# A change to a kernel

A Trainium2 kernel in Tile. Each change is traced through the code before it is run; then its result is given, and at the end why.

## The inputs

The reference program's inputs, by name, type and shape:

~~~text
x: float32 [4, 256, 256]
ctx_2048: float32 [4, 1601, 256]
pos_BxS2: int32 [4, 1601]
itok_BxS_4096_4607: int32 [4, 256]
mask_BxS2_bk0: bool [4, 1601]
L0_attn_qn_g: float32 [256]
L0_attn_qn_b: float32 [256]
L0_attn_kvn_g: float32 [256]
L0_attn_kvn_b: float32 [256]
L0_attn_Wq: float32 [256, 256]
L0_attn_bq: float32 [256]
L0_attn_Wkv: float32 [256, 512]
L0_attn_bkv: float32 [512]
L0_attn_Wo: float32 [256, 256]
L0_attn_bo: float32 [256]
L0_attn_ln_g: float32 [16]
L0_attn_ln_b: float32 [16]
L0_ffn_w_fc: float32 [1024, 256]
L0_ffn_w_proj: float32 [256, 1024]
L1_attn_norm_scale: float32 [256]
L1_attn_conv_w: float32 [256, 1, 4]
L1_attn_conv_b: float32 [256]
L1_attn_in_proj_w: float32 [768, 256]
L1_attn_dt_bias: float32 [256]
L1_attn_head_mix: float32 [16, 16]
L1_attn_out_proj_w: float32 [256, 256]
L1_xattn_Wq: float32 [2048, 256]
L1_xattn_Wk: float32 [512, 256]
L1_xattn_Wv: float32 [512, 256]
L1_xattn_Wo: float32 [256, 2048]
L1_xattn_q_norm_w: float32 [128]
L1_xattn_k_norm_w: float32 [128]
L1_ffn_w_gate: float32 [256, 8]
L1_ffn_wi_0: float32 [8, 256, 128]
L1_ffn_wi_1: float32 [8, 256, 128]
L1_ffn_wo: float32 [8, 128, 256]
~~~

## The kernel

This version passes the check below. Parts that the changes do not touch are left out, as marked.

~~~python
import math
from contextlib import ExitStack
import numpy as np
import concourse.bass as bass
import concourse.tile as tile
from concourse import mybir
from concourse._compat import with_exitstack
F32 = mybir.dt.float32
I32 = mybir.dt.int32
ENGINES = (mybir.EngineType.PE, mybir.EngineType.DVE, mybir.EngineType.Activation, mybir.EngineType.Pool)
U8 = mybir.dt.uint8
BF16 = mybir.dt.bfloat16
AF = mybir.ActivationFunctionType
ALU = mybir.AluOpType
AX = mybir.AxisListType
PSUM = bass.MemoryType.PSUM
P = 128
B, S, D = 4, 256, 256
S2 = 1601
S2P = 1664
NC2 = 13
NKEY = S + S2
NCH = 15
NS = 12
H0, HD0 = 16, 16
NKV, REP, HD1 = 4, 4, 128
FF = 1024
NA = 3
NDB = 3
NROPE = 3
TERN = 20
SIDE = 24
SIDEN = 4
RATE = 1
START = (0, 2, 8, 14)
NE, ME = 8, 128
NEG = -1.0e30
SCALE1 = float(np.float32(1.0) / np.sqrt(HD1).astype(np.float32))
QCLIP = 128.0 - 1e-6
PI_LO = 3.1415925
ROUND = 12582912.0
TWO_PI = (6.28125, 1.9340515e-3, 1.2556275e-6)
def _constants():
    f = np.float32
    p = np.arange(P)
    c = {}
    c["ident"] = np.eye(P, dtype=f)
    c["tri"] = np.where(p[None, :] <= p[:, None], 0.0, NEG).astype(f)
    c["par"] = (p[:, None] // HD0 % 2 == np.arange(2)[None, :]).astype(f)
    def interleaved(ang):
        cos, sin = np.cos(ang.astype(np.float64)), np.sin(ang.astype(np.float64))
        return np.repeat(cos, 2, 1), np.stack([-sin, sin], -1).reshape(len(ang), -1)
    def halves(ang):
        cos, sin = np.cos(ang.astype(np.float64)), np.sin(ang.astype(np.float64))
        return np.concatenate([cos, cos], 1), np.concatenate([-sin, sin], 1)
    t = np.arange(S, dtype=f)[:, None]
    freq0 = (np.arange(0, HD0, 2, dtype=f) / f(HD0)) * np.log(f(30000.0))
    freq1 = f(1.0) / f(10000.0) ** (np.arange(0, 16, 2, dtype=f) / f(16))
    for n, (cc, ss) in (("r0", interleaved(t * freq0[None])), ("r1", halves(t * freq1[None]))):
        for m, a in (("c", cc), ("s", ss)):
            c[n + m] = a.astype(f).reshape(2, P, 16).transpose(1, 0, 2).reshape(P, 32)
    c["ones"] = np.ones((P, P), f)
    freq2 = 1.0 / 10000.0 ** (np.arange(0, HD1, 2) / HD1)
    c["invf"] = np.broadcast_to(freq2.astype(f)[None], (P, 64))
    ch = p // 32
    same = ch[:, None] == ch[None, :]
    c["cum"] = (same & (p[:, None] <= p[None, :])).astype(f)
    c["first"] = (same & (p[:, None] % 32 == 0)).astype(f)
    last = p % 32 == 31
    k8 = np.arange(8)
    selc = [(last[:, None] & (4 * j + ch[:, None] <= k8[None])) for j in range(2)]
    sell = [(last[:, None] & (4 * j + ch[:, None] == k8[None])) for j in range(2)]
    c["selcum"] = np.stack(selc, 1).astype(f).reshape(P, 16)
    c["sellast"] = np.stack(sell, 1).astype(f).reshape(P, 16)
    c["selstab"] = np.broadcast_to((p == 31)[:, None], (P, 8)).astype(f)
    sx = np.zeros((P, 8), f)
    sx[:8] = k8[:, None] < k8[None]
    c["strict8"] = sx
    ex = np.zeros((P, 2, P), f)
    for j in range(2):
        ex[:8, j] = k8[:, None] == 4 * j + ch[None]
    c["expand"] = ex.reshape(P, 2 * P)
    c["dmask"] = (p[:, None] % 16 == np.arange(16)[None]).astype(f)
    c["iota8"] = np.broadcast_to((k8 - 8.0)[None], (P, 8)).astype(f)
    at, off = {}, 0
    for n, a in c.items():
        at[n] = (off, a.shape[1])
        off += a.shape[1]
    return np.ascontiguousarray(np.concatenate(list(c.values()), 1), dtype=f), at
_COLS = ("qg", "qb", "kg", "kb", "ns", "cb", "w0", "w1", "w2", "w3")
_ROWS = {"bqkv": (0, 768), "bo": (768, 256), "dtb": (1024, 256), "qnw": (1280, 128), "knw": (1408, 128)}
NROW = 1536
@with_exitstack
def decoder_kernel(ctx: ExitStack, tc: tile.TileContext, at, t, out):
    nc = tc.nc
    V, A, G, T = nc.vector, nc.scalar, nc.gpsimd, nc.tensor
    const = ctx.enter_context(tc.tile_pool(name="const", bufs=1))
    small = ctx.enter_context(tc.tile_pool(name="small", bufs=2))
    wk = ctx.enter_context(tc.tile_pool(name="wk", bufs=1))
    fr = ctx.enter_context(tc.tile_pool(name="fr", bufs=1))
    psa = ctx.enter_context(tc.tile_pool(name="psa", bufs=1, space=PSUM))
    twos = ExitStack()
    pst = [twos.enter_context(tc.tile_pool(name="pst", bufs=1, space=PSUM))]
    psb = []
    count = [0]
    ring = [0]
    def uid():
        count[0] += 1
        return count[0]
    def p1(name):
        ring[0] += 1
        if psb and ring[0] % 3 == 0:
            return psb[0].tile([P, 512], F32, tag="one", name=name, bufs=2)
        return psa.tile([P, 512], F32, tag="one", name=name, bufs=4)
    def p2(name):
        if pst:
            w = pst[0].tile([P, 1024], F32, tag="two", name=name, bufs=2)
            return w, [w[:, 0:512], w[:, 512:1024]]
        return None, [p1(name + "l"), p1(name + "h")]
    def bank(tag, name):
        return psb[0].tile([P, 512], F32, tag=tag, name=name) if psb else p1(name)
    def second_part():
        twos.close()
        pst.clear()
        psb.append(ctx.enter_context(tc.tile_pool(name="psb", bufs=1, space=PSUM)))
    def fa(b, name, dt=F32):
        return fr.tile([P, 512], dt, tag=f"a{b}", name=name, bufs=NA)
    def fb(b, name):
        return fr.tile([P, 1024], F32, tag=f"b{b}", name=name, bufs=4)
    def db(name):
        return wk.tile([P, 1024], F32, tag="db", name=name, bufs=NDB)
    def sm(shape, tag, name, bufs=2, dt=F32):
        return small.tile(shape, dt, tag=tag, name=name, bufs=bufs)
    xs = [const.tile([P, 2, D], F32, tag=f"x{b}", name=f"x{b}") for b in range(B)]
    def load_x(b):
        nc.sync.dma_start(out=xs[b], in_=t["x"][b].rearrange("(j p) d -> p j d", p=P))
    n_const = t["consts"].shape[1]
    cst = const.tile([P, n_const], F32, tag="cst", name="cst")
    soon = at["ones"][0]
    def load_consts(lo, hi):
        nc.scalar.dma_start(out=cst[:, lo:hi], in_=t["consts"][:, lo:hi])
    load_x(0)
    load_consts(0, soon)
    def cc(name):
        o, n = at[name]
        return cst[:, o : o + n]
    ident = cc("ident")
    cols = const.tile([P, 22], F32, tag="cols", name="cols")
    nc.scalar.dma_start(out=cols, in_=t["cols"])
    def col(name, c):
        k = 2 * _COLS.index(name) + c
        return cols[:, k : k + 1]
    lng, lnb = cols[:, 20:21], cols[:, 21:22]
    qln = const.tile([P, 2, 2], F32, tag="qln", name="qln")
    nhalf = const.tile([P, 4], F32, tag="nhalf", name="nhalf")
    V.memset(nhalf, -0.5)
    hpi = const.tile([P, 1], F32, tag="hpi", name="hpi")
    V.memset(hpi, math.pi / 2)
    def row(r, name):
        o, n = _ROWS[name]
        nc.scalar.dma_start(out=r[:, 0:n], in_=t["rows"][:, o : o + n].to_broadcast([P, n]))
        return r[:, 0:n]
    def weight(w, name, k0, k1, n0, n1, eng=None):
        c, n = (k1 - k0) // P, n1 - n0
        w = w[:, 0 : c * n].rearrange("p (c n) -> p c n", c=c)
        (eng or nc.sync).dma_start(out=w, in_=t[name][k0:k1, n0:n1].rearrange("(c p) n -> p c n", p=P))
        return w
    def moments(xb, nm):
        mv = sm([P, 2, 2], "mv", f"mv_{nm}")
        for j in range(2):
            st = sm([P, 6], "bnst", f"st_{nm}{j}")
            V.bn_stats(st, xb[:, j, :])
            V.bn_aggr(mv[:, j, :], st)
        return mv
    def rsqrt(v, eps, nm, n=2):
        e = sm([P, n], f"rse{n}", f"rse_{nm}")
        V.tensor_scalar(e, v, eps, 1e-30, ALU.add, ALU.max)
        r = sm([P, n], f"rsr{n}", f"rsr_{nm}")
        G.tensor_tensor(r, e, nhalf[:, :n], ALU.pow)
        return r
    def newton(v, nm, n):
        r = sm([P, n], f"nr{n}", f"nr_{nm}")
        ri = r.bitcast(I32)
        V.tensor_scalar(ri, v.bitcast(I32), 1, None, ALU.logical_shift_right)
        V.tensor_scalar(ri, ri, -1.0, float(0x5F3759DF), ALU.mult, ALU.add)
        q = sm([P, n], f"nq{n}", f"nq_{nm}")
        for _ in range(3):
            V.tensor_mul(q, r, r)
            V.scalar_tensor_tensor(q, v, -0.5, q, ALU.mult, ALU.mult)
            V.scalar_tensor_tensor(r, q, 1.5, r, ALU.add, ALU.mult)
        return r
    def twice_normed(mv, eps2, nm):
        arg = sm([P, 4], "arg", f"arg_{nm}")
        V.tensor_scalar(arg[:, 0:2], mv[:, :, 1], 1.0 + eps2, 1e-5 * eps2, ALU.mult, ALU.add)
        V.tensor_scalar(arg[:, 2:4], mv[:, :, 1], 1e-5, None, ALU.add)
        return rsqrt(arg, 0.0, nm, n=4)
    def centred(xh, xb, mv, r):
        xh = xh.rearrange("p (j d) -> p j d", j=2)
        nm = sm([P, 2], "nmr", f"nmr{uid()}", 4)
        V.scalar_tensor_tensor(nm, mv[:, :, 0], -1.0, r[:, 0:2], ALU.mult, ALU.mult)
        for j in range(2):
            A.activation(xh[:, j, :], xb[:, j, :], AF.Identity, bias=nm[:, j : j + 1], scale=r[:, j : j + 1])
        return xh
    def to_features(xh, nm):
        tp = p1(f"tp_{nm}")
        for c in range(2):
            for j in range(2):
                T.transpose(tp[:, c * 256 + j * P : c * 256 + (j + 1) * P], xh[:, j, c * P : (c + 1) * P], ident)
        return tp
    def w512(tag, name):
        return fr.tile([P, 512], F32, tag=tag, name=name, bufs=2 if tag == "ropu" else NROPE)
    def fw(name, k, n, eng, tag):
        n0 = (k // P) * n
        w = w512(tag, name) if n0 == 512 else fr.tile([P, n0], F32, tag=tag, name=name)
        return weight(w, name, 0, k, 0, n, eng)
    wqkv = fw("wqkv", D, 768, nc.sync, "w1")
    rows = fr.tile([P, 1280], F32, tag="w2", name="rows")
# ... lines 218 to 222 left out
    load_consts(soon, n_const)
    wo0 = fw("wo0", D, D, nc.sync, "rope")
    qnw, knw = (row(const.tile([P, HD1], F32, tag=n, name=n), n) for n in ("qnw", "knw"))
    identb = fr.tile([P, P], BF16, tag="identb", name="identb")
    G.tensor_copy(identb, ident)
    trib = fr.tile([P, 3, P], BF16, tag="trib", name="trib")
    G.memset(trib[:, 1, :], 0.0)
    for i in (0, 2):
        G.tensor_copy(trib[:, i, :], cc("tri"))
    gam = []
    kron = w512("ropu", "kron").rearrange("p (c n) -> p c n", c=2)
    def shared_weights():
        for w in (first_weights["wfc"], first_weights["wpj"]):
# ... lines 236 to 241 left out
            gw = fr.tile([P, 1], F32, tag=nm, name=nm)
# ... lines 243 to 255 left out
        hmr = fr.tile([P, 2, 16], F32, tag="hmr", name="hmr")
# ... lines 257 to 263 left out
    def self_attention(b):
# ... lines 265 to 273 left out
        nrm = sm([P, 2], "nrm", f"nrm{b}")
        V.scalar_tensor_tensor(nrm, var, math.sqrt(D) * HD0 ** -0.25, rr[:, 2:4], ALU.mult, ALU.mult)
        n2 = sm([P, 2], "n2", f"n2{b}")
        V.tensor_mul(n2, nrm, nrm)
# ... lines 278 to 314 left out
        for j in range(2):
# ... lines 316 to 318 left out
            for e in range(2):
                (G if b else V).tensor_tensor(
                    t25[:, :, :, e], q5[:, :, :, 1 - e], rs[:, j, None, :, e].to_broadcast([P, 32, 8]), ALU.mult
                )
        yield
        V.tensor_add(t1, t1, t2)
        t13 = t1.rearrange("p (h d) -> p h d", d=HD0)
        mean = sm([P, 64], "hmean", f"hm{b}")
        V.tensor_reduce(mean, t13, AX.X, ALU.add)
        V.tensor_scalar(mean, mean, 1.0 / HD0, None, ALU.mult)
        V.tensor_sub(t13, t13, mean[:, :, None].to_broadcast([P, 64, HD0]))
        yield
        A.activation(t2, t1, AF.Square)
        ss = sm([P, 2, 32], "hss", f"hss{b}")
        V.tensor_reduce(ss, t2.rearrange("p (j h d) -> p j h d", j=2, d=HD0), AX.X, ALU.add)
        for j in range(2):
            V.tensor_scalar(ss[:, j, :], ss[:, j, :], n2[:, j : j + 1], 1e-5, ALU.mult, ALU.add)
        fac = newton(ss.rearrange("p j h -> p (j h)"), f"hf{b}", 64).rearrange("p (j h) -> p j h", j=2)
        for j in range(2):
            V.tensor_scalar(fac[:, j, :], fac[:, j, :], nrm[:, j : j + 1], None, ALU.mult)
# ... lines 339 to 342 left out
        if b == 0:
            for e in range(2):
                V.tensor_scalar(
                    qln[:, e, :], cols[:, 20:22], 1.0 / math.sqrt(HD0), cc("par")[:, e : e + 1], ALU.mult, ALU.mult
                )
        tq = to_features(qkn[:, :, 0:256], f"q{b}")
# ... lines 349 to 353 left out
        A.activation(kT, tk, AF.Identity, bias=lnb, scale=lng)
# ... lines 355 to 357 left out
        for c in range(2):
            for e in range(2):
                nm = f"{b}{c}{e}"
                mx = sm([P, 2, 4], "mx4", f"mx{nm}", 4)
                sums = sm([P, 2, 4], "sums", f"sum{nm}", 4)
                scs, es = [], []
                for u in range(2):
# ... lines 365 to 391 left out
                for u in range(2):
                    tp = p1(f"tpp{nm}{u}")
                    for h in range(2):
                        for j in range(2):
                            T.transpose(tp[:, (2 * h + j) * P : (2 * h + j + 1) * P], es[u][:, h, j * P : (j + 1) * P], ident)
                    A.copy(pT[:, 2 * u : 2 * u + 2, :].rearrange("p h t -> p (h t)"), tp)
                tp = p1(f"tpq{nm}")
                for u in range(2):
                    for h in range(2):
                        T.transpose(tp[:, (2 * u + h) * P : (2 * u + h + 1) * P], es[u][:, h, 256:384], ident)
                for u in range(2):
                    src = tp[:, 2 * u * P : 2 * (u + 1) * P].rearrange("p (h t) -> p h t", h=2)
                    V.tensor_copy(es[u][:, :, 384:512], src)
                yield
                po = p1(f"po{nm}")
# ... lines 407 to 418 left out
                for j in range(2):
                    T.transpose(tb[:, j * P : (j + 1) * P], oT[:, j * P : (j + 1) * P], ident)
                for j in range(2):
                    V.tensor_mul(
# ... lines 423 to 441 left out
    def memory_attention(b):
# ... lines 443 to 452 left out
        pm = p1(f"xpm{b}")
        T.transpose(pm[:, 0:NC2], mf, ident[0:NC2, 0:NC2])
        T.matmul(pm[:, 64:65], lhsT=cc("ones")[0:NC2, :], rhs=cnt, start=True, stop=True)
        mb = sm([P, NC2], "mb", f"mb{b}")
# ... lines 457 to 467 left out
        yield
        ss = []
        for i in range(4):
            n = 4 if i < 3 else 1
            r = P if i < 3 else last
            w = 512 if i < 3 else last
            cT = db(f"xcT{b}{i}")[:, 0 : 2 * w].rearrange("p (c n) -> p c n", c=2)
            nc.sync.dma_start(out=cT, in_=t["ctxT"][b][:, i * 512 : i * 512 + w].rearrange("(c p) n -> p c n", p=P))
            sc = [h[:, k * 256 : k * 256 + 256] for h in p2(f"xsc{b}{i}")[1] for k in range(2)]
            for k in range(n):
                for c in range(2):
                    T.matmul(sc[k][0:r, :], lhsT=cT[:, c, k * P : k * P + r], rhs=hT[:, c, :], start=c == 0, stop=c == 1)
            s = fb(b, f"xs{b}{i}").rearrange("p (k q) -> p k q", k=4) if i < 3 else fa(b, f"xs{b}{i}")[:, None, 0:S]
            for k in range(n):
                A.activation(s[0:r, k, :], sc[k][0:r, :], AF.Identity, bias=mb[0:r, 4 * i + k : 4 * i + k + 1])
            ss.append(s)
            yield
        acc = fb(b, f"xacc{b}").rearrange("p (k q) -> p k q", k=4)
        V.tensor_tensor(acc, ss[0], ss[1], ALU.max)
        V.tensor_tensor(acc, acc, ss[2], ALU.max)
        V.tensor_tensor(acc[0:last, 0, :], acc[0:last, 0, :], ss[3][0:last, 0, :], ALU.max)
        V.tensor_tensor(acc[:, 0:2, :], acc[:, 0:2, :], acc[:, 2:4, :], ALU.max)
        V.tensor_tensor(acc[:, 0, :], acc[:, 0, :], acc[:, 1, :], ALU.max)
        yield
        tm = p1(f"xtm{b}")
        for j in range(2):
            T.transpose(tm[:, j * P : (j + 1) * P], acc[:, 0, j * P : (j + 1) * P], ident)
        mq = sm([P, 2], "xmq", f"xmq{b}")
        V.tensor_reduce(mq, tm[:, 0:S].rearrange("p (j k) -> p j k", j=2), AX.X, ALU.max)
        bc = bank("bc", f"xbc{b}")
        for j in range(2):
            T.transpose(bc[:, j * P : (j + 1) * P], mq[:, j : j + 1].to_broadcast([P, P]), ident)
        yield
        for i, s in enumerate(ss):
            n = 4 if i < 3 else 1
            r = P if i < 3 else last
            s = s[0:r, 0:n, :]
            V.tensor_tensor(s, s, bc[0:r, None, 0:S].to_broadcast([r, n, S]), ALU.subtract)
            A.activation(s, s, AF.Exp, scale=1.0 / math.sqrt(D))
            if i == 1:
                G.tensor_tensor(acc, ss[0], ss[1], ALU.add)
            elif i > 1:
                G.tensor_tensor(acc[0:r, 0:n, :], acc[0:r, 0:n, :], s, ALU.add)
            yield
        G.tensor_tensor(acc[:, 0:2, :], acc[:, 0:2, :], acc[:, 2:4, :], ALU.add)
        G.tensor_tensor(acc[:, 0, :], acc[:, 0, :], acc[:, 1, :], ALU.add)
        po = bank("po", f"xpo{b}")
        for i in range(4):
            n = 4 if i < 3 else 1
            r = P if i < 3 else last
            ct = db(f"xct{b}{i}")[:, 0 : n * D].rearrange("p (c d) -> p c d", c=n)
            nc.sync.dma_start(
                out=ct[0:r], in_=t["ctx"][b, i * 512 : i * 512 + (n - 1) * P + r].rearrange("(c p) d -> p c d", p=r)
            )
            for k in range(n):
                for j in range(2):
                    T.matmul(
                        po[:, j * D : j * D + D], lhsT=ss[i][0:r, k, j * P : (j + 1) * P], rhs=ct[0:r, k, :],
                        start=i == k == 0 and j == 0, stop=i == 3, skip_group_check=True,
                    )
            yield
        ts = p1(f"xts{b}")
        for j in range(2):
            T.transpose(ts[:, j * P : (j + 1) * P], acc[:, 0, j * P : (j + 1) * P], ident)
        s1 = sm([P, 2], "s1", f"xs1{b}")
        V.tensor_reduce(s1, ts[:, 0:S].rearrange("p (j k) -> p j k", j=2), AX.X, ALU.add)
        V.reciprocal(s1, s1)
        V.tensor_scalar(s1, s1, ok, None, ALU.mult)
# ... lines 536 to 538 left out
    def quantised(xn, nm):
        g = sm([P, 1], "qg", f"qg{nm}")
        V.tensor_reduce(g, xn, AX.X, ALU.max, apply_absolute_value=True)
        V.tensor_scalar(g, g, QCLIP / 128.0, None, ALU.mult)
        ng = sm([P, 1], "qng", f"qng{nm}")
        V.tensor_scalar(ng, g, -1.0, None, ALU.mult)
        V.tensor_scalar(xn, xn, g, ng, ALU.min, ALU.max)
    def feed_forward(b):
# ... lines 547 to 560 left out
        for j in range(2):
# ... lines 562 to 569 left out
            if whole is not None:
                A.activation(h, whole, AF.Gelu, scale=gam[0])
            else:
                for f in range(2):
                    A.activation(h[:, f * 512 : (f + 1) * 512], ph[f], AF.Gelu, scale=gam[0])
            hs.append(h)
            yield
        for j in range(2):
# ... lines 578 to 592 left out
            for f in range(2):
                tp = p1(f"ftp{b}{j}{f}")
                for i in range(4):
                    k = 4 * f + i
                    T.transpose(tp[:, i * P : (i + 1) * P], h[:, k * P : (k + 1) * P], ident)
                A.copy(hT[:, 4 * f : 4 * f + 4, :].rearrange("p c t -> p (c t)"), tp)
            yield
# ... lines 600 to 604 left out
    def recurrence(b):
        xb = xs[b]
        xf = xb.rearrange("p j d -> p (j d)")
        mv = moments(xb, f"ss{b}")
        rr = twice_normed(mv, 1e-6, f"ss{b}")
        r1 = rr[:, 2:4]
        yield
# ... lines 612 to 617 left out
        yield
        tp = to_features(xh, f"ss{b}")
        xpc = fb(b, f"xpc{b}")
        xp = xpc[:, 0:512].rearrange("p (c t) -> p c t", c=2)
# ... lines 622 to 648 left out
        A.activation(gate, pgt, AF.Tanh, scale=0.5)
# ... lines 650 to 654 left out
        pf = p2(f"pf{b}")[1]
# ... lines 656 to 672 left out
        A.activation(dt, dt, AF.Ln, bias=1.0)
# ... lines 674 to 678 left out
        T.matmul(pc, lhsT=cc("cum"), rhs=dtf, start=True, stop=True)
# ... lines 680 to 683 left out
        T.matmul(p0, lhsT=cc("first"), rhs=dtf, start=True, stop=True)
        e, ls = el[:, 0:512], el[:, 512:1024]
        V.tensor_add(ls, lg, p0)
        A.activation(e, ls, AF.Exp, scale=-1.0)
# ... lines 688 to 690 left out
        T.matmul(pu, lhsT=cc("cum"), rhs=e, start=True, stop=True)
# ... lines 692 to 711 left out
        A.activation(en, ncd, AF.Exp, scale=-1.0)
# ... lines 713 to 748 left out
    def ea(name):
        return fa(2, name)
    def experts(b):
        xb = xs[b]
        wgt = sm([P, 2, NE], "wgt", f"wgt{b}", 1)
# ... lines 754 to 778 left out
            oh = sm(s8, f"oh{k}", f"oh{b}{k}", 1)
            V.tensor_tensor(oh, lg, m[:, :, None].to_broadcast(s8), ALU.is_equal)
            V.tensor_mul(oh, oh, iota)
            ix = sm([P, 2], "ix", f"ix{b}{k}", 1)
            V.tensor_reduce(ix, oh, AX.X, ALU.min)
            V.tensor_tensor(oh, iota, ix[:, :, None].to_broadcast(s8), ALU.is_equal)
            if k == 0:
                V.scalar_tensor_tensor(lg, oh, NEG, lg, ALU.mult, ALU.add)
            tops.append(m)
            hots.append(oh)
        w2 = sm([P, 2], "w2", f"w2{b}", 1)
        V.tensor_sub(w2, tops[1], tops[0])
        A.activation(w2, w2, AF.Exp)
        yield
        w1 = sm([P, 2], "w1", f"w1{b}", 1)
        V.tensor_scalar(w1, w2, 1.0, None, ALU.add)
        V.reciprocal(w1, w1)
        V.tensor_scalar(w1, w1, 0.5, None, ALU.mult)
        V.tensor_mul(w2, w2, w1)
        gts = sm(s8, "gts", f"gts{b}", 1)
        V.tensor_mul(gts, hots[0], w1[:, :, None].to_broadcast(s8))
        V.tensor_mul(hots[1], hots[1], w2[:, :, None].to_broadcast(s8))
        V.tensor_add(gts, gts, hots[1])
        yield
        for e2 in range(0, NE, 2):
            wi = db(f"wi{b}{e2}").rearrange("p (i c n) -> p i c n", i=2, c=2)
            for i, name in enumerate(("wi0", "wi1")):
                nc.sync.dma_start(
                    out=wi[:, i], in_=t[name][:, e2 * ME : (e2 + 2) * ME].rearrange("(c p) n -> p c n", p=P)
                )
            we = weight(fa(3, f"we{b}{e2}"), "woe", e2 * ME, (e2 + 2) * ME, 0, D)
            for f in range(2):
                e = e2 + f
                ph = p1(f"mph{b}{e}")
                for i in range(2):
                    for c in range(2):
                        T.matmul(
                            ph[:, i * 256 : i * 256 + 256], lhsT=wi[:, i, c, f * ME : (f + 1) * ME], rhs=yT[:, c, :],
                            start=c == 0, stop=c == 1,
                        )
                it = ea(f"it{b}{e}")[:, 0:256]
                A.activation(it, ph[:, 0:256], AF.Tanh, scale=0.5)
                V.scalar_tensor_tensor(it, it, 1.0, ph[:, 0:256], ALU.add, ALU.mult)
                V.tensor_mul(it, it, ph[:, 256:512])
                yield
                pe = p1(f"mpe{b}{e}")
                for j in range(2):
                    T.matmul(pe[:, j * 256 : j * 256 + 256], lhsT=it[:, j * P : (j + 1) * P], rhs=we[:, f, :], start=True, stop=True)
                for j in range(2):
                    V.scalar_tensor_tensor(
                        xb[:, j, :], pe[:, j * 256 : j * 256 + 256], gts[:, j, e : e + 1], xb[:, j, :], ALU.mult, ALU.add
                    )
                yield
        nc.sync.dma_start(out=out[b].rearrange("(j p) d -> p j d", p=P), in_=xb)
        yield
    def before(b):
        for stage in (self_attention, memory_attention, feed_forward, recurrence):
            yield from stage(b)
            if stage is self_attention:
                yield "attended"
    scored = [0]
    def s_tile(name):
        scored[0] += 1
        return fb(1 + (scored[0] - 1) % NS // 4, name).rearrange("p (i n) -> p i n", i=2)
    def run(gen):
        for _ in gen:
            pass
    bt = {}
    gt = {}
    NPAIR = 8
    LAST = NKEY - 14 * P
    def angles(b):
        d = bt.setdefault(b, {})
        pi = wk.tile([P, NCH], I32, tag="pi", name=f"pi{b}")
        nc.sync.dma_start(out=pi, in_=t["pos"][b])
        pf = wk.tile([P, NCH], F32, tag="pf", name=f"pf{b}")
        V.tensor_copy(pf, pi)
        sh = [P, NCH, 64]
        ang, sn = (
            fr.tile([P, 960], F32, tag=n, name=f"{n}{b}")[:, 0 : NCH * 64].rearrange(
                "p (a b) -> p a b", a=NCH
            )
            for n in ("ang", "sn")
        )
        V.tensor_mul(ang, pf[:, :, None].to_broadcast(sh), cc("invf")[:, None, :].to_broadcast(sh))
        yield
        V.tensor_scalar(sn, ang, 1.0 / (2 * math.pi), ROUND, ALU.mult, ALU.add)
        yield
        V.tensor_scalar(sn, sn, ROUND, None, ALU.subtract)
        yield
        for c in TWO_PI:
            V.scalar_tensor_tensor(ang, sn, -c, ang, ALU.mult, ALU.add)
            yield
        V.tensor_scalar(ang, ang, PI_LO, -PI_LO, ALU.min, ALU.max)
        yield
        A.activation(sn, ang, AF.Sin)
        A.activation(ang, ang, AF.Abs)
        A.activation(ang, ang, AF.Sin, bias=hpi, scale=-1.0)
        d["angles"] = (ang, sn)
        yield
    def tables(b, only="kq"):
        d = bt[b]
        ang, sn = d["angles"]
        for nm, n, w in (("k", NCH, knw), ("q", 2, qnw)):
            if nm not in only:
                continue
            tb = [P, n, 64]
            ctab = wk.tile([P, n, HD1], F32, tag=f"c{nm}", name=f"ctab{nm}{b}")
            stab = wk.tile([P, n, HD1], F32, tag=f"s{nm}", name=f"stab{nm}{b}")
            wlo, whi = w[:, None, 0:64].to_broadcast(tb), w[:, None, 64:128].to_broadcast(tb)
            d[nm] = (ctab, stab)
            V.tensor_mul(ctab[:, :, 0:64], ang[:, 0:n, :], wlo)
            V.tensor_mul(ctab[:, :, 64:128], ang[:, 0:n, :], whi)
            yield
            V.scalar_tensor_tensor(stab[:, :, 0:64], sn[:, 0:n, :], -1.0, whi, ALU.mult, ALU.mult)
            V.tensor_mul(stab[:, :, 64:128], sn[:, 0:n, :], wlo)
            yield
    def normed_tokens(b):
        mv = moments(xs[b], f"xb{b}")
        r1 = rsqrt(mv[:, :, 1], 1e-5, f"xb{b}")
        bt[b]["centred"] = lambda: centred(fa(0, f"bxh{b}"), xs[b], mv, r1)
    def token_features(b):
        tp = to_features(bt[b]["xh"], f"xb{b}")
        yT = fa(0, f"yTb{b}")
        A.copy(yT, tp)
        bt[b]["yT"] = yT.rearrange("p (c t) -> p c t", c=2)
    def rope_tiles(nm):
        sq = fr.tile([P, 4, HD1], F32, tag="sqr", name=f"sq{nm}")
        return sq, *(w512(t, f"{t}{nm}").rearrange("p (h d) -> p h d", h=4) for t in ("rope", "ropu"))
    def rotate(src, ctab, stab, sq, r, u):
        A.activation(sq, src, AF.Square)
        V.tensor_mul(r, src, ctab)
        V.tensor_mul(u[:, :, 0:64], src[:, :, 64:128], stab[:, :, 0:64])
        V.tensor_mul(u[:, :, 64:128], src[:, :, 0:64], stab[:, :, 64:128])
    def factor(sq, r, u, n, nm, mean, eps, rn):
        G.tensor_tensor(r[:, 0:n, :], r[:, 0:n, :], u[:, 0:n, :], ALU.add)
        ss = sm([P, 4], "ss4", f"ss{nm}", 4)
        V.tensor_reduce(ss[:, 0:n], sq[:, 0:n, :], AX.X, ALU.add)
        V.tensor_scalar(ss[:, 0:n], ss[:, 0:n], mean, eps, ALU.mult, ALU.add)
        G.tensor_tensor(rn, ss[:, 0:n], nhalf[:, 0:n], ALU.pow)
    def normed(r, rn, n):
        for q in range(n):
            A.activation(r[:, q, :], r[:, q, :], AF.Copy, scale=rn[:, q : q + 1])
    def odd(tag, name):
        return fr.tile([P, 2 * FF], F32, tag=tag, name=name)
    def tiles(b, g):
        if (b, g) not in gt:
            gt[b, g] = {
                "kT": odd("w3", f"kTb{b}{g}") if g % 2 else wk.tile([P, NKEY], F32, tag="kT", name=f"kTb{b}{g}"),
                "v": (
                    odd("w4", f"vb{b}{g}")[:, 0 : NCH * HD1] if g % 2 else wk.tile([P, NCH * HD1], F32, tag="v", name=f"vb{b}{g}")
                ).rearrange("p (c d) -> p c d", c=NCH),
                "kn": sm([P, NCH], f"kn{g % 2}", f"kn{b}{g}", 1),
                "wkv": weight(
                    wk.tile([P, 512], F32, tag="wkv", name=f"wkv{b}{g}", bufs=2), "wkv1", 0, D, g * 256, (g + 1) * 256
                ),
            }
        return gt[b, g]
    def prep_q(b, g, j):
        d, e = bt[b], tiles(b, g)
        if j == 0:
            e["wq"] = weight(
                fb(0, f"wq{b}{g}"), "wq1", 0, D, g * 512, (g + 1) * 512
            )
            e["qT"] = fb(0, f"qTb{b}{g}").rearrange("p (h t) -> p h t", h=4)
        nm = f"q{b}{g}{j}"
        pq = p1(f"p{nm}")
        for c in range(2):
            T.matmul(pq, lhsT=d["yT"][:, c, j * P : (j + 1) * P], rhs=e["wq"][:, c, :], start=c == 0, stop=c == 1)
        ctab, stab = (a[:, j : j + 1, :].to_broadcast([P, 4, HD1]) for a in d["q"])
        rn = sm([P, 4], "rn4", f"rn{nm}", 4)
        sq, r, u = rope_tiles(nm)
        rotate(pq.rearrange("p (h d) -> p h d", h=4), ctab, stab, sq, r, u)
        factor(sq, r, u, 4, nm, 1.0, HD1 * 1e-6, rn)
        yield
        normed(r, rn, 4)
        yield
        tp = p1(f"tp{nm}")
        for h in range(4):
            T.transpose(tp[:, h * P : (h + 1) * P], r[:, h, :], ident)
        A.copy(e["qT"][:, :, j * P : (j + 1) * P], tp.rearrange("p (h t) -> p h t", h=4))
    def load_wo(b, g):
        w = fr.tile([P, 1280 if g % 2 else 1536], F32, tag=f"w{1 + g % 2}", name=f"wo{b}{g}")
        gt[b, g]["wo"] = weight(w, "wo1", g * 512, (g + 1) * 512, 0, D)
    def prep_kv(b, g, i):
        d, e = bt[b], tiles(b, g)
        nm = f"k{b}{g}{i}"
        n = min(4, NCH - 4 * i)
        k0 = max(0, 4 * i - 2)
        w = (4 * i + n - 2 - k0) * P
        cT = db(f"cT{nm}")[:, 0 : 2 * w].rearrange("p (c n) -> p c n", c=2)
        nc.sync.dma_start(out=cT, in_=t["ctxT"][b][:, k0 * P : k0 * P + w].rearrange("(c p) n -> p c n", p=P))
        sq, r, u = rope_tiles(nm)
        for h in range(0, n, 2):
            m = min(2, n - h)
            pk = p1(f"p{nm}{h}").rearrange("p (c n) -> p c n", c=2)
            for q in range(m):
                k = 4 * i + h + q
                for c in range(2):
                    o = (k - 2 - k0) * P
                    src = d["yT"][:, c, k * P : (k + 1) * P] if k < 2 else cT[:, c, o : o + P]
                    T.matmul(pk[:, q, :], lhsT=src, rhs=e["wkv"][:, c, :], start=c == 0, stop=c == 1)
            ctab, stab = (a[:, 4 * i + h : 4 * i + h + m, :] for a in d["k"])
            rotate(pk[:, 0:m, 0:HD1], ctab, stab, *(a[:, h : h + m, :] for a in (sq, r, u)))
            A.copy(e["v"][:, 4 * i + h : 4 * i + h + m, :], pk[:, 0:m, HD1:256])
        factor(sq, r, u, n, nm, 1.0 / HD1, 1e-6, e["kn"][:, 4 * i : 4 * i + n])
        yield
        tp = p1(f"tp{nm}")
        for q in range(n):
            T.transpose(tp[:, q * P : (q + 1) * P], r[:, q, :], ident)
        w = min(512, NKEY - 512 * i)
        A.copy(e["kT"][:, 512 * i : 512 * i + w], tp[:, 0:w])
    def before_head(b, g):
        if g == 0:
            if b == 0:
                yield from angles(b)
            yield from tables(b)
        late = None
        for i in (1, 2, 3):
            gen = prep_kv(b, g, i)
            next(gen)
            yield
            if late:
                run(late)
                yield
            late = gen
        run(late)
        yield "context"
        late = None
        if g == 0:
            normed_tokens(b)
            bt[b]["xh"] = bt[b]["centred"]()
            yield
            token_features(b)
        for gen in (prep_q(b, g, 0), prep_q(b, g, 1), prep_kv(b, g, 0)):
            next(gen)
            yield
            if late:
                run(late)
                yield
            late = gen
        run(late)
    class Pair:
        def __init__(self, b, g, h):
            self.b, self.g, self.h, self.nm = b, g, h, f"{b}{g}{h}"
            self.s = []
            self.rows = [P] * (NPAIR - 1) + [LAST]
            self.wide = [2] * (NPAIR - 1) + [1]
        def score(self, c):
            e = gt[self.b, self.g]
            q = e["qT"][:, self.h : self.h + 2, :].rearrange("p h t -> p (h t)")
            n, w = self.rows[c], self.wide[c]
            s = s_tile(f"s{self.nm}{c}")
            self.s.append(s)
            if c == 0:
                self.acc = fa(0, f"acc{self.nm}")
            for i in range(w):
                k = 2 * c + i
                pc = p1(f"bsc{self.nm}{k}")
                T.matmul(pc[0:n, :], lhsT=e["kT"][:, k * P : k * P + n], rhs=q, start=True, stop=True)
                A.activation(s[0:n, i, :], pc[0:n, :], AF.Copy, scale=e["kn"][0:n, k : k + 1])
                if k == 0:
                    V.tensor_scalar(self.acc, pc, e["kn"][:, 0:1], None, ALU.mult)
                else:
                    V.scalar_tensor_tensor(self.acc[0:n, :], pc[0:n, :], e["kn"][0:n, k : k + 1], self.acc[0:n, :], ALU.mult, ALU.max)
        def maximum(self):
            nm, acc = self.nm, self.acc
            tm = p1(f"tm{nm}")
            for i in range(4):
                T.transpose(tm[:, i * P : (i + 1) * P], acc[:, i * P : (i + 1) * P], ident)
            mq = sm([P, 4], "mq", f"mq{nm}")
            V.tensor_reduce(mq, tm.rearrange("p (i k) -> p i k", i=4), AX.X, ALU.max)
            yield
            self.bc = bank("bc", f"bc{nm}")
            for i in range(4):
                T.transpose(self.bc[:, i * P : (i + 1) * P], mq[:, i : i + 1].to_broadcast([P, P]), ident)
        def exponential(self, c):
            n, w, s = self.rows[c], self.wide[c], self.s[c]
            V.tensor_tensor(
                s[0:n, 0:w, :], s[0:n, 0:w, :], self.bc[0:n, None, :].to_broadcast([n, w, 512]), ALU.subtract
            )
            A.activation(s[0:n, 0:w, :], s[0:n, 0:w, :], AF.Exp)
            if c == 1:
                self.sum = fr.tile([P, 2, 512], F32, tag="sum", name=f"sum{self.nm}")
                G.tensor_tensor(self.sum, self.s[0], s, ALU.add)
            elif c > 1:
                G.tensor_tensor(self.sum[0:n, 0:w, :], self.sum[0:n, 0:w, :], s[0:n, 0:w, :], ALU.add)
        def weigh(self, c):
            e = gt[self.b, self.g]
            if c == 0:
                self.po = bank("po", f"bpo{self.nm}")
            n = self.rows[c]
            for i in range(self.wide[c]):
                k = 2 * c + i
                T.matmul(self.po, lhsT=e["v"][0:n, k, :], rhs=self.s[c][0:n, i, :], start=k == 0, stop=k == NCH - 1)
        def finish(self):
            b, g, nm = self.b, self.g, self.nm
            e, su = gt[b, g], self.sum
            G.tensor_tensor(su[:, 0, :], su[:, 0, :], su[:, 1, :], ALU.add)
            aT = fa(1, f"aT{nm}")
            e[self.h] = aT
            A.copy(aT, self.po)
            yield
            ts = p1(f"ts{nm}")
            for i in range(4):
                T.transpose(ts[:, i * P : (i + 1) * P], su[:, 0, i * P : (i + 1) * P], ident)
            rs = sm([P, 4], "rs", f"rs{nm}")
            V.tensor_reduce(rs, ts.rearrange("p (i k) -> p i k", i=4), AX.X, ALU.add)
            V.reciprocal(rs, rs)
            yield
            rb = p1(f"rb{nm}")
            for i in range(4):
                T.transpose(rb[:, i * P : (i + 1) * P], rs[:, i : i + 1].to_broadcast([P, P]), ident)
            V.tensor_mul(aT, aT, rb)
            yield
            if self.h == 2:
                pw = p1(f"bpw{b}{g}")
                for j in range(2):
                    for h in range(4):
                        o = (h % 2) * 256 + j * P
                        T.matmul(
                            pw[:, j * 256 : j * 256 + 256], lhsT=e[h - h % 2][:, o : o + P], rhs=e["wo"][:, h, :],
                            start=h == 0, stop=h == 3,
                        )
                xf = xs[b].rearrange("p j d -> p (j d)")
                V.tensor_add(xf, xf, pw)
    heads = [(b, g) for b in range(B) for g in range(NKV)]
    pairs = [Pair(b, g, h) for b, g in heads for h in (0, 2)]
    QA, KA, HB, HC = (3, 7), (11, 13, 15, 17), 3, 6
    DE, DW = 10, 11
    places, taken = {}, set()
    STEPS = NPAIR * len(pairs) + DW + 5
    def put(place, gen, last=False, bank=False):
        while bank and place in taken:
            place += 1
        if bank:
            taken.add(place)
        places.setdefault(place, []).append((gen, last))
        return place
    def loader(b, g):
        load_wo(b, g)
        yield
    def tokens(b):
        normed_tokens(b)
        yield
        bt[b]["xh"] = bt[b]["centred"]()
        yield
        token_features(b)
        yield
    for n, pair in enumerate(pairs):
        e = NPAIR * n + NPAIR - 1
        gen = pair.maximum()
        put(2 * e + 2, gen, bank=True)
        put(2 * e + 5, gen, True)
        e += DW
        gen = pair.finish()
        put(2 * e + 1, gen)
        put(2 * e + 4, gen, bank=True)
        put(2 * e + 7, gen, pair.h == 0, bank=True)
        if pair.h:
            put(2 * e + 10, gen, True, bank=True)
    for k, (b, g) in enumerate(heads):
        base = 32 * (k - 1)
        if k:
            if g == 0:
                gen = angles(b)
                for i in range(9):
                    put(base - 81 + 6 * i, gen, i == 8)
                gen = tokens(b)
                for i, o in enumerate((-8, -6, -3)):
                    put(base + o, gen, i == 2, i == 2)
                for o, n in ((-5, "q"), (-3, "q"), (7, "k"), (11, "k")):
                    gen = tables(b, n) if o in (-5, 7) else gen
                    put(base + o, gen, o in (-3, 11))
            for f, when in ((prep_q, QA), (prep_kv, KA)):
                for i, o in enumerate(when):
                    gen = f(b, g, i)
                    spot = put(base + 2 * o, gen, bank=f is prep_q)
                    if f is prep_q:
                        put(spot + HB, gen)
                    put(spot + HC, gen, True, True)
        gen = loader(b, g)
        put(base + 60, gen, True)
    for b in range(B - 1):
        gen = experts(b)
        spot = 2 * (64 * (b + 1) + 17)
        for i in range(23):
            spot = put(spot, gen, i == 22, i not in (0, 1, 2, 5, 6)) + (5 if i > 6 else 3)
    def others(place):
        for gen, last in places.pop(place, ()):
            if last:
                run(gen)
            else:
                next(gen)
    def steps():
        for s in range(STEPS):
            n, c = divmod(s, NPAIR)
            m, i = divmod(s - DE, NPAIR)
            if 0 <= m < len(pairs):
                pairs[m].exponential(i)
            if n < len(pairs):
                pairs[n].score(c)
            others(2 * s)
            m, i = divmod(s - DW, NPAIR)
# ... lines 1183 to 1186 left out
    def behind(gen, end=None):
# ... lines 1188 to 1193 left out
        for i in ins[n:]:
            if i.engine in ENGINES and i.engine in latest:
                tc.add_manual_dep(
# ... lines 1197 to 1206 left out
    while not all(through):
        for b, gen in enumerate(gens):
            if tick >= START[b] and not through[b]:
                stage = (behind if b and tick < START[b] + 2 else next)(gen, "through")
                through[b] = stage == "through"
                if stage == "attended" and b == B - 1:
                    win = fw("win", D, 768, nc.sync, "w1")
                    wout = fw("wout", D, D, nc.sync, "rope")
                    second_part()
        if tick == 4:
# ... lines 1217 to 1220 left out
        if through[0] and psb:
            if said != "first":
                said = next(first, "first")
            else:
                for _ in range(RATE):
                    if step < 8 and through[1 + step // 4]:
                        step = next(work) + 1
        elif tick >= SIDE and tick % SIDEN == 0 and said != "context":
            said = behind(first)
        tick += 1
# ... lines 1231 to 1234 left out
def kernel(**inputs):
# ... lines 1236 to 1238 left out
    consts, at = _constants()
# ... lines 1240 to 1245 left out
    def two(a):
        return a.reshape(2, P).T
    conv = i["L1_attn_conv_w"].reshape(D, 4)
    cols = [
        two(i["L0_attn_qn_g"]), two(i["L0_attn_qn_b"]), two(i["L0_attn_kvn_g"]), two(i["L0_attn_kvn_b"]),
        two(i["L1_attn_norm_scale"]), two(i["L1_attn_conv_b"]), *(two(conv[:, k]) for k in range(4)),
        np.tile(i["L0_attn_ln_g"], 8)[:, None], np.tile(i["L0_attn_ln_b"], 8)[:, None],
# ... lines 1253 to 1255 left out
    ]
    kv = np.stack([i["L1_xattn_Wk"].reshape(NKV, HD1, D), i["L1_xattn_Wv"].reshape(NKV, HD1, D)], 1)
    hm = np.repeat(i["L1_attn_head_mix"], 16, 0).reshape(2, P, 16).transpose(1, 0, 2)
    arrays = {
# ... lines 1260 to 1273 left out
        "hmrep": hm,
        "wkv1": kv.reshape(2 * NKV * HD1, D).T,
        "wq1": i["L1_xattn_Wq"].T,
        "wo1": i["L1_xattn_Wo"].T,
# ... lines 1278 to 1284 left out
    for name, a in arrays.items():
        a = np.ascontiguousarray(a)
        feed[f"in_{name}"] = a
        aps[name] = nc.dram_tensor(f"in_{name}", a.shape, mybir.dt.from_np(a.dtype), kind="ExternalInput").ap()
    out = nc.dram_tensor("out", (B, S, D), F32, kind="ExternalOutput").ap()
# ... lines 1290 to 1294 left out
~~~

## The check

Each version is built for the chip and then run in the instruction-level simulator with its race detector on. The run must end, and the outputs must be finite and agree with the reference within bounds. A version can fail by a data race, a semaphore race, a deadlock, NaN or inf, wrong values, a read of memory that it has not written, or a refusal by the build. The simulator fills memory that was never written with NaN and refuses most reads of bytes that still belong to an earlier tile. Tile gives a tile its slot at its first write; tiles of one tag take their slots in the order in which the code first writes them, while other ready work may be reordered; a deadlock over slots is found when the kernel is built.

## Change 1, to the kernel above

~~~diff
--- before.py
+++ after.py
@@ -32,7 +32,7 @@
 SIDE = 24
 SIDEN = 4
 RATE = 1
-START = (0, 2, 8, 14)
+START = (0,1,2,8)
 NE, ME = 8, 128
 NEG = -1.0e30
 SCALE1 = float(np.float32(1.0) / np.sqrt(HD1).astype(np.float32))
~~~

### Trace

1. The diff has one hunk. `START` goes from (0, 2, 8, 14) to (0, 1, 2, 8). It is read only in the tick loop, at `tick >= START[b]` and `tick < START[b] + 2`. It changes the trace order of the four `before(b)` generators, and with it the first-write order of shared tags such as PSUM "one" and "two", "db", small tags, and "bc"/"po" after `second_part()`. No shape, engine or size changes.

2. Relative lags. Old: b1 is 2 behind b0, b2 is 8, b3 is 14 (b3 minus b1 is 12, b3 minus b2 is 6). New: 1, 2, 8 (b3 minus b1 is 7, b3 minus b2 is 6). Batches 0, 1 and 2 now run one tick apart. The calls to `behind` fall on ticks 1-2 for b1, 2-3 for b2 and 8-9 for b3.

3. Python order against `if tick == 4:`. The body of that block (in lines 1217 to 1220) is left out, as are most of `shared_weights` and `behind`. By tick 4, b0 has taken 5 steps in both versions. b1 has now taken 4 and b2 has taken 3, both fewer than b0. Anything made at tick 4 is needed no earlier by a follower than by b0, so no name is read earlier than before.

4. `qln` is written only under `if b == 0:`. In each tick the loop visits b0 first, and b0 starts at tick 0. Batch b reaches that segment at b0's tick plus START[b], which is later. The write is traced before any read.

5. Do the per-batch tags see more pressure? `fa` and `fb` use tags `a{b}` (3 slots) and `b{b}` (4 slots), private during `before`. `work` borrows them under `through[1 + step // 4]`, a flag and not a tick. `first` borrows `fa(0)` and `fb(0)` after "context", under `through[0] and psb`. These gates move along with the schedule.

6. Small tags held across a yield. Can three batches one tick apart exhaust a two-slot tag?
`nrm` and `n2` come from `sm([P, 2], "nrm", ...)` and `sm([P, 2], "n2", ...)`, with default `bufs=2` and a tag shared by all batches. Both are written by VectorE at the head of `self_attention`. `n2` is last read in `V.tensor_scalar(ss[:, j, :], ss[:, j, :], n2[:, j : j + 1], ...)` and `nrm` in the `fac` scaling. At least two printed yields lie between write and read: the one after the `t25` products and the one after `V.tensor_sub(t13, ...)`. Lines 278 to 314 are left out and can only add yields.

7. Ticks, with w the segment of the write and L ≥ 2 the segments to the last read.
Old: b0 holds slot 0 over w to w+L, b1 holds slot 1 over w+2 to w+2+L, and b2 writes at w+8. That fits for L ≤ 8.
New: b0 holds over w to w+L, b1 over w+1 to w+1+L, and b2 writes at w+2.
With L = 2, b0's segment in tick w+2 is traced before b2's, so slot 0 is released in time. With L ≥ 3, b2's write is traced while both slots are live.

8. Is that a deadlock? Not by itself. Tile gives the slot at the first write and may reorder other ready work, so b2's write waits until b0's read is done. A cycle needs b0's path to that read to pass through a tile ordered after something of b2 that depends on `nrm2`. Apart from `V.tensor_mul(n2, nrm, nrm)`, the printed readers of `n2` and `nrm` come late in b2, so the early b2 work on PSUM "one" need not depend on them. `behind` adds edges from the stepped generator to earlier `latest` instructions. In ticks 2-3 these bind b2 behind b0 and b1, not the reverse, as far as the printed lines show. No cycle follows from this pair.

9. PSUM "two" (`bufs=2`, 4 banks) and "one" (`bufs=4`). In `memory_attention`, `sc` is written and evacuated within one segment. `bc = bank("bc", ...)` lives across five yields and `po` across four. Before `second_part()` both come from `p1`. b3 attends at tick 8+N, with N the length of `self_attention`, and b0 attends at N. The window of 8 ticks holds b0's setup and four score segments, then the maximum and `bc` around step 7 or 8. So b0 and perhaps b1 take `bc` from "one", and the rest use the single-slot "bc" and "po".

10. Single-slot `bc`. Two batches one tick apart would both want it. The later transpose waits for the earlier batch's four subtractions, which need only its `ss` and `bc`. That serializes and completes. For `po`: b0's matmuls need `ct` from "db" (3 slots, ordered). The order is ct00, ct01, ct10, ct02, ct11, ct20, ct03. `po1` waits for `po0` to be released, which needs ct03. ct10 and ct11 are held until `po1` starts, and ct20 until `po2` starts. ct01 and ct02 free their slots, so ct10, ct11 and ct20 fill all three slots. ct03 is ordered after them and finds none.

11. Check that `po` is single-slot by then. `po` comes about 5 steps after `bc`, near tick N+12, later than `second_part()` at N+8. So all three batches use `psb` "po" from a pool with `bufs=1`. The cycle is: ct03 waits for a "db" slot, the slots wait for `po1`/`po2`, and those wait for `po0`, which waits for ct03. In the old order, b0's `po` fell near or before N+14 in "one", so the sharing did not arise.

12. Weighing. The slot cycle of steps 10 and 11 rests on printed lines and tag order, and it should be found at build, before any run. The tick counts depend on a few omitted yields, but the margin is several ticks. A deadlock is expected.

Verdict before the run: it deadlocks (chance of passing: 8 in 100).

### Result

The version deadlocked.

~~~text
DeadlockException: Deadlock detected!
Tile wkv02_4126 (needed by I-4127, InstDMACopy from kernel.py::166) is waiting for a slot of tag 'wkv' of pool 'wk' (bufs=2); all of that tag's slots are held by wkv00_3058, wkv01_3707.
Tile wo01_4449 (needed by I-4450, InstDMACopy from kernel.py::166) is waiting for a slot of tag 'w2' of pool 'fr' (bufs=1); all of that tag's slots are held by rows_89.
Tile wgt1_8290 (needed by I-8291, InstDMACopy from kernel.py::754) is waiting for a slot of tag 'wgt' of pool 'small' (bufs=1); all of that tag's slots are held by wgt0_6089.
Tile wo00_3963 (needed by I-3964, InstDMACopy from kernel.py::166) is waiting for a slot of tag 'w1' of pool 'fr' (bufs=1); all of that tag's slots are held by win_1988.
Tile ang1_3790 (needed by I-3792, InstTensorTensor from kernel.py::863) is waiting for a slot of tag 'ang' of pool 'fr' (bufs=1); all of that tag's slots are held by ang0_1235.
Tile pi3_7956 (needed by I-7957, InstDMACopy from kernel.py::853) is waiting for a slot of tag 'pi' of pool 'wk' (bufs=1); all of that tag's slots are held by pi2_5755.
Tile pf2_5757 (needed by I-5758, InstTensorCopy from kernel.py::855) is waiting for a slot of tag 'pf' of pool 'wk' (bufs=1); all of that tag's slots are held by pf1_3788.
Tile xpo1_2164 (needed by I-2167, InstMatmult from kernel.py::524) is waiting for a slot of tag 'po' of pool 'psb' (bufs=1); all of that tag's slots are held by xpo0_2118.
Tile xct03_2225 (needed by I-2226, InstDMACopy from kernel.py::519) is waiting for a slot of tag 'db' of pool 'wk' (bufs=3); all of that tag's slots are held by xct10_2165, xct11_2196, xct20_2209.
Tile xs12_2341 (needed by I-2342, InstTensorReduce from kernel.py::533) is waiting for a slot of tag 's1' of pool 'small' (bufs=2); all of that tag's slots are held by xs10_2261, xs11_2300.
If the tiles on a line above must be live at the same time, raise bufs= for their tag or give some of them another tag.
  line 1290, in kernel: with tile.TileContext(nc) as tc:
~~~

## Trying a fix

Steps 10 and 11 found this cycle: `xct03_2225` waits at tag `db` behind `xct10_2165`, `xct11_2196` and `xct20_2209`, while `xpo1_2164` waits for `xpo0_2118`. A repair must give each batch's last `ct` a slot outside `db`; its 256 columns fit private `a{b}`.

~~~diff
--- before.py
+++ after.py
@@ -516,5 +516,5 @@
             n = 4 if i < 3 else 1
             r = P if i < 3 else last
-            ct = db(f"xct{b}{i}")[:, 0 : n * D].rearrange("p (c d) -> p c d", c=n)
+            ct = (db(f"xct{b}{i}") if i < 3 else fa(b, f"xct{b}{i}"))[:, 0 : n * D].rearrange("p (c d) -> p c d", c=n)
             nc.sync.dma_start(
                 out=ct[0:r], in_=t["ctx"][b, i * 512 : i * 512 + (n - 1) * P + r].rearrange("(c p) d -> p c d", p=r)
~~~

`xpo0` can finish while three later tiles fill `db`; then `xpo1` frees two slots for `xct12` and `xct21`, and `xpo2` follows. No space is added. Tag `a{b}` already holds `xs{b}3`, so one of its three slots must be free, which is likely once scoring ends. The main risk is a second slot cycle in the left-out feed-forward or recurrence lines, where three batches also run one tick apart. Chance of passing: 62 in 100.

The patched version passed the check.

The patched version passed, though no chip ran it. This bears out steps 10 and 11: the patch cures the fault for the check, with `START = (0,1,2,8)` kept whole and no slot count raised. What it gives up is one slot of `a{b}` from the last context load until the matmuls have read it. The try's "A repair must" is too strong: an order that puts `xct03` before the waiting tiles, or more slots for `db` or `po` where space allows, would break the same cycle. That a slot there comes free, and the risk named in feed-forward and recurrence, were guesses at left-out lines; the pass shows only that they caused no deadlock here.

## Why change 1 failed

Tile's rule decides the case: tiles of one tag are first written in code order, so a last input ordered behind tiles that wait for the same accumulator can be shut out of its pool.

In the original, a lag of 2 put only one tile of batch 1 ahead of batch 0's last. `second_part()` also came 14 ticks after batch 0 attended, so the accumulator of batch 0 was drawn from `p1`.

On a chip. The build stops while the instructions are being ordered, so no program exists and nothing reaches a chip.

The trace in hindsight. Steps 10 and 11 decided it.

Step 9 is false in "`bc` ... lives across five yields": four yields lie between its transposes and the last subtraction.

Step 11 gives one protection of the old order and omits the other, the order of the tiles in "db".

The message settles that `xpo0` came from `psb`. It names no wait on `nrm`, `n2` or `bc`, the suspicions of steps 6 to 8 and 10, and with the cycle gone none of them stopped the patched version.

Steps 3 and 8 rested on left-out lines, and the tick counts of steps 7, 9 and 11 on left-out yields.

To carry over. When a change alters how generators interleave, write out the first-write order of each shared tag around any accumulator whose tag has fewer slots than users. Check that tiles waiting for that accumulator cannot fill the pool before its holder gets its last input.
